# A change to a kernel

A Trainium2 kernel in raw Bass. Each change is traced through the code before it is run; then its result is given, and at the end why.

## The inputs

From the reference program:

~~~python
kernel_name = 'mk_gps_d2_gnn_r8_ed2c9f'
~~~

The reference program's inputs, by name, type and shape:

~~~text
x: float32 [1250, 512]
src: int32 [40000]
dst: int32 [40000]
L0_gnn_gamma: float32 [3, 512]
L0_gnn_beta: float32 [3, 512]
L0_gnn_W: float32 [3, 512, 512]
L0_gnn_b: float32 [3, 512]
L0_mix_Wqkv: float32 [512, 1536]
L0_mix_Wout: float32 [512, 512]
L0_mix_bout: float32 [512]
L0_ffn_gate_w: float32 [16, 512]
L0_ffn_re_w1: float32 [16, 512, 256]
L0_ffn_re_b1: float32 [16, 256]
L0_ffn_re_w2: float32 [16, 256, 512]
L0_ffn_re_b2: float32 [16, 512]
L0_ffn_se_w1: float32 [2, 512, 256]
L0_ffn_se_b1: float32 [2, 256]
L0_ffn_se_w2: float32 [2, 256, 512]
L0_ffn_se_b2: float32 [2, 512]
L1_gnn_W1: float32 [512, 1024]
L1_gnn_a_src1: float32 [4, 256]
L1_gnn_a_dst1: float32 [4, 256]
L1_gnn_b1: float32 [1024]
L1_gnn_W2: float32 [1024, 1024]
L1_gnn_a_src2: float32 [4, 256]
L1_gnn_a_dst2: float32 [4, 256]
L1_gnn_b2: float32 [1024]
L1_gnn_Wfc: float32 [1024, 512]
L1_gnn_bfc: float32 [512]
L1_mix_Wqkv: float32 [1536, 512]
L1_mix_temperature: float32 [8, 1, 1]
L1_mix_Wproj: float32 [512, 512]
L1_mix_bproj: float32 [512]
L1_ffn_gate_w: float32 [512, 16]
L1_ffn_gate_b: float32 [16]
L1_ffn_shared_w1: float32 [512, 768]
L1_ffn_shared_b1: float32 [768]
L1_ffn_shared_w2: float32 [384, 512]
L1_ffn_shared_b2: float32 [512]
L1_ffn_shared_act: float32 [5]
L1_ffn_expert_w1: float32 [16, 512, 768]
L1_ffn_expert_b1: float32 [16, 768]
L1_ffn_expert_w2: float32 [16, 384, 512]
L1_ffn_expert_b2: float32 [16, 512]
L1_ffn_expert_act: float32 [16, 5]
~~~

## The kernel

This version passes the check below. Parts that the changes do not touch are left out, as marked.

~~~python
from contextlib import ExitStack
import concourse.bass as bass
import numpy as np
from concourse import mybir
from concourse.alu_op_type import AluOpType as ALU
ACT = mybir.ActivationFunctionType
AX_X = mybir.AxisListType.X
F32 = mybir.dt.float32
F16 = mybir.dt.float16
BF16 = mybir.dt.bfloat16
I32 = mybir.dt.int32
U16 = mybir.dt.uint16
P = 128
NODES = 1250
TS = 125
NT = NODES // TS
D = 512
KT = D // P
CHUNKS = [(0, 500), (500, 500), (1000, 250)]
# ... lines 20 to 23 left out
GROUP = 4
# ... lines 25 to 32 stand in the diff
    return (top * NODES + NE * (slots - 1)) // slots
HEADS = 4
HC = 256
class Arena:
    def __init__(self, whole, start, end):
        self.whole, self.at, self.end = whole, start, end
    def take(self, words, parts=P):
        a = self.at
        self.at += words
        assert self.at <= self.end, (self.at, self.end)
        return self.whole[0:parts, a:a + words]
# ... lines 44 to 48 left out
    def sem(name):
        taken.append(nc.alloc_semaphore(name=f"{name}_{stage}"))
        return taken[-1]
# ... lines 52 to 59 left out
def bcast_mid(ap, n):
    return ap.unsqueeze(1).to_broadcast([ap.shape[0], n, ap.shape[1]])
def bcast_last(ap, n):
    return ap.unsqueeze(2).to_broadcast([ap.shape[0], ap.shape[1], n])
def stage_setup(nc, st, x):
    with ExitStack() as ctx:
        sem = stage_semaphores(nc, ctx)
        x_loaded, zeroed = sem("x_loaded"), sem("zeroed")
        block = ctx.enter_context(nc.Block())
        @block.sync
        def _(sp):
            sp.dma_start(st.res3, x.rearrange("(t p) d -> p t d", p=TS)).then_inc(x_loaded, 16)
            sp.wait_ge(x_loaded, 16)
# ... lines 73 to 88 stand in the diff
        def _(dve):
# ... lines 90 to 96 left out
def stage_layernorm(nc, st, ar, kept=None):
    stats = ar.take(NT * 6, TS).rearrange("p (t s) -> p t s", s=6)
    moments = ar.take(NT * 2, TS).rearrange("p (t s) -> p t s", s=2)
    std, rstd, shift = (ar.take(NT, TS) for _ in range(3))
    NB = 3 if kept is None else NT
    normed = ar.take(3 * D, TS).rearrange("p (b d) -> p b d", b=3) if kept is None else kept
    with ExitStack() as ctx:
        sem = stage_semaphores(nc, ctx)
# ... lines 105 to 109 left out
        def _(dve):
# ... lines 111 to 116 left out
            dve.reciprocal(rstd, std).then_inc(rstd_ready, 1)
# ... lines 118 to 121 left out
            dve.wait_ge(rstd_ready, 2)
# ... lines 123 to 129 stand in the diff
            for t in range(NT):
# ... lines 131 to 145 left out
def stage_mix(nc, st, ar, wqkv, wout, bout, temperature=None):
# ... lines 147 to 166 left out
        sem = stage_semaphores(nc, ctx)
        w_loaded, wo_loaded, b_loaded, t_loaded, raw_loaded = (
            sem("w_loaded"), sem("wo_loaded"), sem("b_loaded"), sem("t_loaded"),
            [sem(f"raw_loaded{b}") for b in range(RAWS)])
# ... lines 171 to 392 left out
    rows = ar.take(2 * NODES, TS).rearrange("p (b n) -> p b n", b=2)
# ... lines 394 to 397 left out
        sem = stage_semaphores(nc, ctx)
        edges_loaded, nodes_ready, ends_ready = sem("edges_loaded"), sem("nodes_ready"), sem("ends_ready")
        edges_turned, least_ready, step, bound_ready = (
            sem("edges_turned"), sem("least_ready"), sem("step"), sem("bound_ready"))
        iota_ready, zeros_ready, hot_ready, hot_free = (
            sem("iota_ready"), sem("zeros_ready"), sem("hot_ready"), sem("hot_free"))
        rows_summed, rows_copied, rows_turned, counts_placed = (
            sem("rows_summed"), sem("rows_copied"), sem("rows_turned"), sem("counts_placed"))
# ... lines 406 to 570 left out
def stage_graph(nc, st, ar, gamma, beta, weights, bias):
# ... lines 572 to 586 left out
    X = st.turned
    fc = [(f, c) for f in range(KT) for c in range(3)]
    with ExitStack() as ctx:
        sem = stage_semaphores(nc, ctx)
        w_loaded, w_used, par_loaded = sem("w_loaded"), sem("w_used"), sem("par_loaded")
        step, deg_ready, root_ready, diag_ready, row_spread, row_ready = (
            sem("step"), sem("deg_ready"), sem("root_ready"), sem("diag_ready"), sem("row_spread"), sem("row_ready"))
# ... lines 594 to 597 left out
        final_turned, added, par_turned, own_set, own_free = (
            sem("final_turned"), sem("added"), sem("par_turned"), sem("own_set"), sem("own_free"))
# ... lines 600 to 743 left out
    top, shared, shared_weight, swiglu = 4, 2, 0.5, False
    slots, early = P, 3
    ff, blocks, w1_cols = 256, 2, 256
    gate_w, gate_b = "L0_ffn_gate_w", None
    w1, b1, w2, b2 = "L0_ffn_re_w1", "L0_ffn_re_b1", "L0_ffn_re_w2", "L0_ffn_re_b2"
    sw1, sb1, sw2, sb2 = "L0_ffn_se_w1", "L0_ffn_se_b1", "L0_ffn_se_w2", "L0_ffn_se_b2"
class L1_EXPERTS:
    top, shared, shared_weight, swiglu = 2, 1, 1.0, True
    slots, early = P, 1
    ff, blocks, w1_cols = 384, 3, 768
    gate_w, gate_b = "L1_ffn_gate_w", "L1_ffn_gate_b"
    w1, b1, w2, b2 = "L1_ffn_expert_w1", "L1_ffn_expert_b1", "L1_ffn_expert_w2", "L1_ffn_expert_b2"
    sw1, sb1, sw2, sb2 = "L1_ffn_shared_w1", "L1_ffn_shared_b1", "L1_ffn_shared_w2", "L1_ffn_shared_b2"
    act, sact = "L1_ffn_expert_act", "L1_ffn_shared_act"
def load_expert(sp, rt, kind, ins, e):
    if e:
        sp.wait_ge(rt.w1_loaded, 32 * e)
    w1, w2, b1 = rt.slot_parts(rt.ring[:, RING_EXPERTS - 1 - e % RING_EXPERTS, :])
# ... lines 762 to 766 left out
def stage_experts(nc, st, ar, kind, ins, kept, out=None):
    total = NE + kind.shared
    rt = State()
    rt.most_pairs = most_pairs(kind)
    W, F = kind.w1_cols, kind.blocks
    SLOT = KT * W + F * D + W
    rt.ring = ar.whole[:, ar.end - RING_EXPERTS * SLOT:ar.end].rearrange("p (r n) -> p r n", r=RING_EXPERTS)
    rt.slot_parts = lambda slot: (slot[:, 0:KT * W].rearrange("p (k n) -> p k n", k=KT),
                                  slot[:, KT * W:KT * W + F * D].rearrange("p (f n) -> p f n", f=F),
# ... lines 776 to 798 stand in the diff
    combine, bias1, act5, clamps = rt.combine, rt.bias1, rt.act5, rt.clamps
    w1, w2 = rt.shared_w1, rt.shared_w2
    comb = combine.rearrange("p (t e) -> p t e", t=NT)
    gw_rows = ar.take(D, NE)
    gw = ar.take(KT * NE).rearrange("p (k e) -> p k e", k=KT)
# ... lines 804 to 814 stand in the diff
    SLOTS, MAX_PAIRS = kind.slots, rt.most_pairs
    LEVELS = -(-NODES // SLOTS)
    levels = ar.take(LEVELS, TS)
    over = ar.take(NE * LEVELS, TS).rearrange("p (e m) -> p e m", e=NE)
    steps, ends_a, ends_b, base = (ar.take(NE, TS) for _ in range(4))
    step_no, ended = ar.take(2 * MAX_PAIRS, TS), ar.take(2 * MAX_PAIRS * NE, TS)
# ... lines 821 to 824 left out
    slot_f = ar.take(kind.top * NT, TS).rearrange("p (k t) -> p k t", k=kind.top)
# ... lines 826 to 833 stand in the diff
    NU = len(units)
    if SW:
# ... lines 836 to 839 left out
        b1g = bias1.rearrange("p (m x) -> p m x", m=2)
    else:
# ... lines 842 to 847 stand in the diff
        gw_loaded, gb_loaded, b_loaded, act_loaded, gw_turned, gw_placed = (
            sem("gw_loaded"), sem("gb_loaded"), sem("b_loaded"), sem("act_loaded"), sem("gw_turned"), sem("gw_placed"))
        logits_made, logits_placed, logits_ready = sem("logits_made"), sem("logits_placed"), sem("logits_ready")
# ... lines 851 to 860 stand in the diff
        block = ctx.enter_context(nc.Block())
        @block.sync
        def _(sp):
            if kind.gate_b:
                sp.dma_start(gw, ins[kind.gate_w].rearrange("(k p) e -> p k e", p=P)).then_inc(gw_loaded, 16)
                sp.dma_start(gb, ins[kind.gate_b].unsqueeze(0).to_broadcast([TS, NE])).then_inc(gb_loaded, 16)
                sp.dma_start(act5[:, 0:NE * 5].rearrange("p (o x) -> p o x", o=1),
                             ins[kind.act].rearrange("e a -> (e a)").unsqueeze(0).unsqueeze(0)
                             .to_broadcast([P, 1, NE * 5])).then_inc(act_loaded, 16)
                sp.dma_start(act5[:, NE * 5:],
# ... lines 871 to 879 stand in the diff
                sp.dma_start(w1[n], s1[n].rearrange("(k p) n -> p k n", p=P)).then_inc(w1_loaded[n], 16)
            for n in range(kind.shared):
                sp.dma_start(w2[n], s2[n].rearrange("(k p) n -> p k n", p=P)).then_inc(w2_loaded, 16)
# ... lines 883 to 890 stand in the diff
        @block.gpsimd
        def _(pool):
            pool.memset(comb[:, :, NE:total], kind.shared_weight).then_inc(shared_set, 1)
# ... lines 894 to 910 stand in the diff
# ... lines 911 to 921 left out
            for t in range(NT):
                pe.wait_ge(logits_placed, t // 4 + 1)
# ... lines 924 to 930 stand in the diff
                    last = pe.transpose(st.bank[4][:, m * NB:(m + 1) * NB], halves[:, m, :], st.ident[0:NB, 0:NB])
# ... lines 932 to 953 left out
            for t in range(NT):
                c, at = t // 4, (t % 4) * TS
                last = pe.transpose(st.bank[1 + c][0:total, at:at + TS], comb[:, t, :], st.ident[0:TS, 0:TS])
            last.then_inc(comb_turned, 1)
            pe.wait_ge(w2_loaded, 16 * (kind.shared + 2))
# ... lines 959 to 965 stand in the diff
                bank = st.bank[DOWN[t % len(DOWN)]]
                for n in range(kind.shared):
# ... lines 968 to 973 left out
        def _(act):
# ... lines 975 to 993 left out
            for m, (n, c, f) in enumerate(units):
                c0, cn = CHUNKS[c]
                act.wait_ge(up_ready, m + 1)
                if SW:
                    if m == 0:
# ... lines 999 to 1005 stand in the diff
                                   bias=b1g[:, 1, col:col + 1]).then_inc(up_taken, 1)
# ... lines 1007 to 1013 stand in the diff
                    act.nop().then_inc(up_taken, 1)
                    if m == COUNT_AFTER:
                        act.wait_ge(soft, 5)
                        act.activation(logits, logits, ACT.Exp).then_inc(exp_ready, 1)
# ... lines 1018 to 1024 left out
        def find_places(dve):
            done = [0]
            def link(ins):
                done[0] += 1
# ... lines 1029 to 1035 stand in the diff
            for t in range(NT):
                link(dve.tensor_tensor(run[:, t + 1, :], run[:, t, :], per_tile[:, t, :], ALU.add))
# ... lines 1038 to 1045 left out
            link(dve.tensor_scalar(base, base, float(SLOTS), None, ALU.mult))
            link(dve.tensor_tensor(place_f, within, run[:, 0:NT, :], ALU.add))
# ... lines 1048 to 1059 stand in the diff
            link(dve.tensor_copy(rt.expert_of, expert_f))
# ... lines 1061 to 1079 left out
        def _(dve):
# ... lines 1081 to 1105 left out
            dve.tensor_tensor(probs, logits, bcast_last(top1, NE), ALU.subtract).then_inc(step, 1)
            dve.wait_ge(exp_ready, 1)
            dve.tensor_reduce(total_p, probs, AX_X, ALU.add).then_inc(step, 1)
            dve.wait_ge(step, 3)
            dve.reciprocal(total_p, total_p).then_inc(step, 1)
# ... lines 1111 to 1145 stand in the diff
            if SW:
                dve.wait_ge(clamp_step, 5)
# ... lines 1148 to 1156 left out
                def mix(m):
# ... lines 1158 to 1165 left out
                    dve.scalar_tensor_tensor(out=hid[n][:, f, c0:c0 + cn], in0=U, scalar=own[:, 2:3], in1=S,
                                             op0=ALU.add, op1=ALU.mult).then_inc(hid_ready, 1)
                for m in range(NU):
                    clip(m)
# ... lines 1170 to 1176 stand in the diff
                                         op0=ALU.mult, op1=ALU.add).then_inc(down_added, 1)
def stage_attention(nc, st, ar, ins):
    slots_w = ar.take(5 * NT * ONCOL, TS)
    st.slots = slots_w.rearrange("p (s t d) -> p s t d", s=5, t=NT)
    region = ar.take(2 * NT * (NODES // 2))
    rows = ar.take(4 * NODES)
    st.turned = rows.rearrange("p (k n) -> p k n", k=KT)
    spare = ar.take(2 * NODES)
    st.brow = ar.take(HEADS * HC, TS)
    diag = ar.take(8 * TS, TS).rearrange("p (b n) -> p b n", b=2)
    small = [ar.take(NT * HEADS, TS).rearrange("p (t h) -> p t h", t=NT) for _ in range(6)]
    st.top_own, st.top_all, st.top_col, st.top_diag = (
        ar.take(HEADS, TS), ar.take(HEADS, TS), ar.take(1, HEADS), ar.take(HEADS, HEADS))
# ... lines 1190 to 1196 left out
    at = 8 * HEADS * HC
# ... lines 1198 to 1211 left out
        sem = stage_semaphores(nc, ctx)
# ... lines 1213 to 1230 left out
            def turn(t):
                if t >= 2:
                    pe.wait_ge(tile_placed, 2 * (t - 1))
                for k in range(8):
                    last = turn_tile(pe, st, t, k, st.bank[4 + 2 * (t % 2) + k // 4], (k % 4) * TS)
                    if k % 4 == 3:
                        last.then_inc(tile_turned, 1)
# ... lines 1238 to 1300 left out
        sem = stage_semaphores(nc, ctx)
# ... lines 1302 to 1440 left out
        sem = stage_semaphores(nc, ctx)
        w_loaded, b_loaded, res_biased = sem("w_loaded"), sem("b_loaded"), sem("res_biased")
# ... lines 1443 to 1455 left out
            def turn(t):
                if t >= 2:
                    pe.wait_ge(tile_placed, 2 * (t - 1))
                for k in range(8):
                    last = turn_tile(pe, st, t, k, st.bank[4 + 2 * (t % 2) + k // 4], (k % 4) * TS)
                    if k % 4 == 3:
                        last.then_inc(tile_turned, 1)
# ... lines 1463 to 1491 left out
def stage_routed(nc, st, ar, kind, ins, rt, out):
    F, W, SW = kind.blocks, kind.w1_cols, kind.swiglu
    R = RING_EXPERTS
# ... lines 1495 to 1512 stand in the diff
        clamps = rt.clamps.rearrange("p (m x) -> p m x", m=2)
        gate, up, sig = ([ar.take(F * P) for _ in range(2)] for _ in range(3))
    UP = [[0, 1], [2, 3]] if SW else [[0], [2]]
# ... lines 1516 to 1530 stand in the diff
            return eng.value_load(rt.pairs[0:1, 0:1], min_val=1, max_val=rt.most_pairs - 1)
# ... lines 1532 to 1535 left out
        sums = rt.sums
        @block.sync
        def _(sp):
# ... lines 1539 to 1544 left out
            sp.wait_ge(all_added, 1)
            if out is None:
                sp.dma_start(st.res3, sums[1:NODES + 1, :].rearrange("(t p) d -> p t d", p=TS)).then_inc(sums_read, 16)
            else:
                sp.dma_start(out, sums[1:NODES + 1, :]).then_inc(sums_read, 16)
# ... lines 1550 to 1582 stand in the diff
                for b in (1, 0):
                    tile(i, i * 2 + (2 - b), b)
# ... lines 1585 to 1590 stand in the diff
            def turn(g, b, loads):
                pe.wait_ge(rows_loaded[b], loads)
                pe.wait_ge(xt_placed, g + 1)
                for k in range(KT):
                    last = pe.transpose(st.bank[XT][:, k * P:(k + 1) * P], rows[b][:, k * P:(k + 1) * P], st.ident)
                last.then_inc(rows_turned, 1)
# ... lines 1597 to 1627 left out
            more = more_pairs(pe)
# ... lines 1629 to 1639 left out
            turn_hidden(g, 1)
# ... lines 1641 to 1648 stand in the diff
            def squash(g, b):
# ... lines 1650 to 1652 left out
                else:
# ... lines 1654 to 1671 stand in the diff
                for b in (1, 0):
                    g = i * 2 + (2 - b)
# ... lines 1674 to 1703 stand in the diff
                    dve.wait_ge(up_ready, g * PARTS + (h + 1))
# ... lines 1705 to 1707 left out
                own.then_inc(up_biased, 1)
            def swiglu(g, b):
# ... lines 1710 to 1722 left out
                dve.scalar_tensor_tensor(out=hid[b], in0=up[b], scalar=own_act[b][:, 2:3], in1=sig[b],
# ... lines 1724 to 1730 stand in the diff
            if SW:
                swiglu(0, 0)
            more = more_pairs(dve)
            with dve.Fori(0, more) as i:
                for b in (1, 0):
                    g = i * 2 + (2 - b)
                    bias(g, b)
# ... lines 1738 to 1748 stand in the diff
        whole = ctx.enter_context(nc.sbuf_tensor("arena", [P, words], F32))
        st = State()
        st.bank = [ctx.enter_context(nc.psum_tensor(f"bank{i}", [P, 512], F32)) for i in range(8)]
        st.bank = [b[:, :] for b in st.bank]
        held = Arena(whole, 0, DYN)
        st.res3 = held.take(NT * D, TS).rearrange("p (t d) -> p t d", d=D)
# ... lines 1755 to 1771 stand in the diff
        st.counts_words = ar.take(NT * NODES, TS)
        st.counts = st.counts_words.rearrange("p (t n) -> p t n", t=NT)
        st.turned = ar.take(KT * NODES).rearrange("p (k n) -> p k n", k=KT)
# ... lines 1775 to 1779 left out
        st.in_deg, st.out_deg = own.take(NT, TS), own.take(NT, TS)
        stage_adjacency(nc, st, Arena(whole, own.at, words), ins["src"], ins["dst"])
        stage_graph(nc, st, Arena(whole, own.at, words), ins["L0_gnn_gamma"], ins["L0_gnn_beta"],
# ... lines 1783 to 1789 stand in the diff
        own.take(5 * NT * ONCOL + 2 * NT * (NODES // 2))
        st.turned = own.take(KT * NODES).rearrange("p (k n) -> p k n", k=KT)
        free = SplitArena(whole, [(DYN, own.at - KT * NODES), (own.at, words)])
        stage_layernorm(nc, st, Arena(whole, own.at, words))
        stage_mix(nc, st, free, ins["L1_mix_Wqkv"], ins["L1_mix_Wproj"],
                  ins["L1_mix_bproj"], ins["L1_mix_temperature"])
# ... lines 1796 to 1802 stand in the diff
    def __init__(self, whole, ranges):
        self.parts = [Arena(whole, a, b) for a, b in ranges]
    def take(self, words, parts=P):
        for a in self.parts:
            if a.at + words <= a.end:
                return a.take(words, parts)
        raise AssertionError("no room")
# ... lines 1810 to 1822 left out
~~~

## The check

Each version is built for the chip and then run in the instruction-level simulator with its race detector on. The run must end, and the outputs must be finite and agree with the reference within bounds. A version can fail by a data race, a semaphore race, a deadlock, NaN or inf, wrong values, a read of memory that it has not written, or a refusal by the build. The simulator fills memory that was never written with NaN and refuses most reads of bytes that still belong to an earlier tile.

## Change 1, to the kernel above

~~~diff
--- before.py
+++ after.py
@@ -25,8 +25,9 @@
 EPS = 1e-5
 ONCOL = 257
 NE = 16
-ROW = 532
+ROW = D + NE
 RING_EXPERTS = 3
+AHEAD = 4
 def most_pairs(kind):
     return (routed_steps(kind.top, kind.slots) + 1) // 2
 def routed_steps(top, slots):
@@ -73,16 +74,12 @@
         @block.gpsimd
         def _(pool):
             pool.memset(st.ident, 0.0).then_inc(zeroed, 1)
-            pool.memset(st.tri, 0.0).then_inc(zeroed, 1)
             pool.memset(st.before, 0.0).then_inc(zeroed, 1)
-            pool.wait_ge(zeroed, 3)
+            pool.wait_ge(zeroed, 2)
             pool.affine_select(out=st.before, in_=st.before, compare_op=ALU.is_ge, fill=1.0,
                                base=0, pattern=[[-1, TS]], channel_multiplier=1)
             pool.affine_select(out=st.ident, in_=st.ident, compare_op=ALU.not_equal, fill=1.0,
                                base=0, pattern=[[-1, P]], channel_multiplier=1)
-            tri = st.tri.rearrange("p (e j) -> p e j", j=16)
-            pool.affine_select(out=tri, in_=tri, compare_op=ALU.is_ge, fill=1.0,
-                               base=0, pattern=[[-1, 16], [1, 16]], channel_multiplier=0)
             pool.iota(st.iota16, pattern=[[1, NODES]], base=0, channel_multiplier=0,
                       allow_small_or_imprecise_dtypes=True)
         @block.vector
@@ -123,7 +120,7 @@
             for t in range(NT):
                 if t >= NB:
                     dve.wait_ge(turned_ready, t - 2)
-                dve.tensor_scalar(normed[:, t % NB, 0:D], st.res3[:, t, :], rstd[:, t:t + 1],
+                dve.tensor_scalar(normed[:, t % NB, :], st.res3[:, t, :], rstd[:, t:t + 1],
                                   shift[:, t:t + 1], ALU.mult, ALU.add).then_inc(normed_ready, 1)
         @block.tensor
         def _(pe):
@@ -776,23 +773,25 @@
                                   slot[:, KT * W + F * D:SLOT])
     rt.w1_loaded, rt.w2_loaded, rt.sums_set = (
         nc.alloc_semaphore(name=f"{what}_{kind.top}") for what in ("w1_loaded", "w2_loaded", "sums_set"))
-    rt.routed, rt.sums = st.routed[0 if out is None else 1], st.sums
+    rt.table, rt.sums = st.table, st.sums
     rt.combine = ar.take(NT * total, TS)
-    rt.bias1 = ar.take(total * kind.w1_cols // P)
+    rt.bias1 = ar.take(kind.shared * kind.w1_cols // P)
     rt.act5 = ar.take(total * 5) if kind.swiglu else None
     rt.clamps = ar.take(total * 4) if kind.swiglu else None
-    rt.place = ar.take(kind.top * NT, TS).bitcast(I32).rearrange("p (k t) -> p k t", k=kind.top)
+    rt.row_of = ar.take((2 * rt.most_pairs + AHEAD) * 2).bitcast(I32).rearrange("p (g w) -> p g w", w=2)
+    rt.first_rows = ar.take(2).bitcast(I32)
+    rt.gather_rows = [ar.take(ROW) for _ in range(2)]
+    rt.rows_loaded = [nc.alloc_semaphore(name=f"rows_loaded{b}_{kind.top}") for b in range(2)]
     rt.expert_of, rt.ring_of = (ar.take(2 * rt.most_pairs, TS).bitcast(I32) for _ in range(2))
     rt.done_by = ar.take(NE, TS).bitcast(I32)
     rt.landed_by = [ar.take(2 * rt.most_pairs, TS).bitcast(I32) for _ in range(2)]
     rt.pairs = ar.take(1, TS).bitcast(I32)
-    rt.scattered = nc.alloc_semaphore(name=f"scattered_{kind.top}")
     rt.rows = kept
     own = ar if out is None else Arena(ar.whole, *st.counts16_at)
     rt.shared_w1 = [own.take(KT * kind.w1_cols).rearrange("p (k n) -> p k n", k=KT) for _ in range(kind.shared)]
     rt.shared_w2 = [own.take(kind.blocks * D).rearrange("p (f n) -> p f n", f=kind.blocks) for _ in range(kind.shared)]
     stage_front(nc, st, Arena(ar.whole, ar.at, ar.end - kind.early * SLOT), kind, ins, rt)
-    stage_routed(nc, st, SplitArena(ar.whole, [(DYN, DYN + KT * NODES + NT * ROW), (ar.at, ar.end - RING_EXPERTS * SLOT)]),
+    stage_routed(nc, st, SplitArena(ar.whole, [(DYN, DYN + KT * NODES + NT * D), (ar.at, ar.end - RING_EXPERTS * SLOT)]),
                  kind, ins, rt, out)
 def stage_front(nc, st, ar, kind, ins, rt):
     total, F, SW = NE + kind.shared, kind.blocks, kind.swiglu
@@ -804,11 +803,22 @@
     gb = ar.take(NE, TS)
     logits, probs, picked = (ar.take(NT * NE, TS).rearrange("p (t e) -> p t e", t=NT) for _ in range(3))
     top1, total_p = ar.take(NT, TS), ar.take(NT, TS)
-    above, equal = (ar.take(NT * NE * NE, TS).rearrange("p (t e j) -> p t e j", t=NT, e=NE) for _ in range(2))
     comb_t = ar.take(NODES, total)
     logits_t = comb_t[0:NE, :]
     grid = lambda: ar.take(NT * NE, TS).rearrange("p (t e) -> p t e", t=NT)
-    rank, place_f, pick = grid(), grid(), grid()
+    left, place_f, pick, desc = grid(), grid(), grid(), grid()
+    chosen = [grid() for _ in range(kind.top)]
+    best, best_desc = ar.take(NT, TS), ar.take(NT, TS)
+    TILES = 2 * rt.most_pairs
+    lanes = ar.take(P, TS)
+    token = ar.take(2 * NT, TS).rearrange("p (w t) -> p w t", w=2)
+    tile_f, lane_f = (ar.take(kind.top * NT, TS).rearrange("p (k t) -> p k t", k=kind.top) for _ in range(2))
+    is_lane = ar.take(kind.top * NT * P // 2, TS).bitcast(BF16).rearrange("p (k t n) -> p k t n", k=kind.top, t=NT)
+    is_tile = ar.take(NT * TILES, TS).rearrange("p (t n) -> p t n", t=NT)
+    of_tile = ar.take(kind.top * NT * TILES, TS).bitcast(BF16).rearrange("p (k t w n) -> p k t w n", k=kind.top, t=NT, w=2)
+    from_row, to_row, no_token = ar.take(TILES), ar.take(TILES), ar.take(TILES)
+    spare_row = ar.take(1)
+    first_rows = rt.first_rows
     mask_flat = ar.take(NT * NE, TS)
     mask = mask_flat.rearrange("p (t e) -> p t e", t=NT)
     run = ar.take((NT + 1) * NE, TS).rearrange("p (t e) -> p t e", t=NT + 1)
@@ -826,8 +836,8 @@
     b2 = ar.take(D, total)
     brow_w = 2 * P if SW else P
     per = kind.w1_cols // brow_w
-    b1_rows = ar.take(brow_w, total * per)
-    NB = total * per
+    NB = kind.shared * per
+    b1_rows = ar.take(brow_w, NB)
     exps = ar.take(total * 2).rearrange("p (e m) -> p e m", m=2) if SW else None
     hid = [ar.take(F * NODES).rearrange("p (f n) -> p f n", f=F) for _ in range(kind.shared)]
     units = [(n, c, f) for n in range(kind.shared) for c in range(len(CHUNKS)) for f in range(F)]
@@ -842,6 +852,7 @@
         UP = [(1,), (2,), (3,)]
     COUNT_AFTER = 2 if SW else 4
     DOWN = [4, 5, 6, 7]
+    ROWS_AT = 3
     TAKES = len(UP[0])
     with ExitStack() as ctx:
         sem = stage_semaphores(nc, ctx)
@@ -851,10 +862,12 @@
         b1_turned, b1_placed, step, exp_ready, comb_ready = (
             sem("b1_turned"), sem("b1_placed"), sem("step"), sem("exp_ready"), sem("comb_ready"))
         shared_set, comb_turned, comb_placed = sem("shared_set"), sem("comb_turned"), sem("comb_placed")
-        soft, clamp_step, chain = sem("soft"), sem("clamp_step"), sem("chain")
+        soft, clamp_step, chain, ranked = sem("soft"), sem("clamp_step"), sem("chain"), sem("ranked")
         w1_loaded, w2_loaded = [sem(f"w1_loaded{n}") for n in range(kind.shared)], sem("w2_loaded")
-        counted, counts_used, iotas_ready, mask_ready, slots_known = (
-            sem("counted"), sem("counts_used"), sem("iotas_ready"), sem("mask_ready"), sem("slots_known"))
+        counted, counts_used, iotas_ready, mask_ready = (
+            sem("counted"), sem("counts_used"), sem("iotas_ready"), sem("mask_ready"))
+        table_set, marks_ready, rows_found, rows_known, first_copied, knowing = (
+            sem("table_set"), sem("marks_ready"), sem("rows_found"), sem("rows_known"), sem("first_copied"), sem("knowing"))
         up_ready, up_taken, hid_ready = sem("up_ready"), sem("up_taken"), sem("hid_ready")
         gate_ready, up_clipped, sig_ready, mixed = sem("gate_ready"), sem("up_clipped"), sem("sig_ready"), sem("mixed")
         down_ready, down_added = sem("down_ready"), sem("down_added")
@@ -871,9 +884,8 @@
                              ins[kind.sact].unsqueeze(0).to_broadcast([P, 5])).then_inc(act_loaded, 16)
             else:
                 sp.dma_start(gw_rows, ins[kind.gate_w]).then_inc(gw_loaded, 16)
-            sp.dma_start(b1_rows[0:NE * per, :], ins[kind.b1].rearrange("e (f n) -> (e f) n", n=brow_w)).then_inc(b_loaded, 16)
             sb1 = ins[kind.sb1].rearrange("(f n) -> f n", n=brow_w) if SW else ins[kind.sb1].rearrange("e (f n) -> (e f) n", n=brow_w)
-            sp.dma_start(b1_rows[NE * per:NB, :], sb1).then_inc(b_loaded, 16)
+            sp.dma_start(b1_rows, sb1).then_inc(b_loaded, 16)
             s1 = [ins[kind.sw1]] if SW else [ins[kind.sw1][n] for n in range(kind.shared)]
             s2 = [ins[kind.sw2]] if SW else [ins[kind.sw2][n] for n in range(kind.shared)]
             for n in range(kind.shared):
@@ -883,8 +895,12 @@
             sp.dma_start(b2[0:NE, :], ins[kind.b2]).then_inc(w2_loaded, 16)
             sb2 = ins[kind.sb2].unsqueeze(0) if SW else ins[kind.sb2]
             sp.dma_start(b2[NE:total, :], sb2).then_inc(w2_loaded, 16)
+            sp.dma_start(rt.table[1:NODES + 1, 0:D].rearrange("(t p) d -> p t d", p=TS), rt.rows).then_inc(table_set, 16)
             for e in range(kind.early):
                 load_expert(sp, rt, kind, ins, e)
+            sp.wait_ge(comb_ready, 1)
+            sp.dma_start(rt.table[1:NODES + 1, D:ROW].rearrange("(t p) e -> p t e", p=TS),
+                         comb[:, :, 0:NE]).then_inc(table_set, 16)
             for t in range(NT):
                 sp.wait_ge(down_added, t + 1)
                 sp.dma_start(rt.sums[1 + t * TS:1 + (t + 1) * TS, :], st.res3[:, t, :]).then_inc(rt.sums_set, 16)
@@ -894,17 +910,26 @@
             for out, by in ((levels, SLOTS), (step_no, 1), (even, 2)):
                 pool.iota(out, pattern=[[by, out.shape[1]]], base=0, channel_multiplier=0,
                           allow_small_or_imprecise_dtypes=True).then_inc(iotas_ready, 1)
-            pool.iota(rt.rows[:, :, D], pattern=[[TS, NT]], base=1, channel_multiplier=1,
+            pool.iota(lanes, pattern=[[1, P]], base=0, channel_multiplier=0,
                       allow_small_or_imprecise_dtypes=True).then_inc(iotas_ready, 1)
-            pool.wait_ge(iotas_ready, 4)
-            pool.wait_ge(slots_known, 1)
-            pool.wait_ge(st.routed_zeroed, 16 * len(st.made_rows))
-            for k in range(kind.top):
-                for t in range(NT):
-                    pool.indirect_dma_start(
-                        out=rt.routed, out_offset=bass.IndirectOffsetOnAxis(
-                            ap=rt.place[:, k, t:t + 1].bitcast(mybir.dt.uint32), axis=0),
-                        in_=rt.rows[:, t, :], in_offset=None).then_inc(rt.scattered, 16)
+            pool.iota(desc, pattern=[[0, NT], [-1, NE]], base=NE, channel_multiplier=0,
+                      allow_small_or_imprecise_dtypes=True).then_inc(iotas_ready, 1)
+            pool.iota(token[:, 0, :], pattern=[[1, NT]], base=1, channel_multiplier=0,
+                      allow_small_or_imprecise_dtypes=True).then_inc(iotas_ready, 1)
+            pool.iota(token[:, 1, :], pattern=[[0, NT]], base=0, channel_multiplier=1,
+                      allow_small_or_imprecise_dtypes=True).then_inc(iotas_ready, 1)
+            pool.iota(spare_row, pattern=[[0, 1]], base=NODES + 1, channel_multiplier=1,
+                      allow_small_or_imprecise_dtypes=True).then_inc(iotas_ready, 1)
+            pool.wait_ge(rows_known, 1)
+            pool.wait_ge(table_set, 32)
+            for b in range(2):
+                pool.tensor_copy(first_rows[:, b:b + 1], rt.row_of[:, b, 1:2]).then_inc(first_copied, 1)
+            pool.wait_ge(first_copied, 2)
+            for b in range(2):
+                pool.indirect_dma_start(
+                    out=rt.gather_rows[b], out_offset=None, in_=rt.table,
+                    in_offset=bass.IndirectOffsetOnAxis(ap=first_rows[:, b:b + 1].bitcast(mybir.dt.uint32), axis=0)
+                    ).then_inc(rt.rows_loaded[b], 16)
         @block.tensor
         def _(pe):
             pe.wait_ge(gw_loaded, 16)
@@ -924,7 +949,7 @@
                 last = pe.transpose(st.bank[0][0:TS, t * NE:(t + 1) * NE], logits_t[:, t * TS:(t + 1) * TS],
                                     st.ident[0:NE, 0:NE])
             last.then_inc(logits_ready, 1)
-            pe.wait_ge(b_loaded, 32)
+            pe.wait_ge(b_loaded, 16)
             if SW:
                 halves = b1_rows.rearrange("p (n m) -> p m n", m=2)
                 for m in range(2):
@@ -959,7 +984,17 @@
             pe.wait_ge(counts_used, 1)
             pe.wait_ge(b1_placed, 1)
             pe.wait_ge(comb_placed, 3)
-            for t in range(NT):
+            def find_rows():
+                pe.wait_ge(marks_ready, 1)
+                for k in range(kind.top):
+                    for t in range(NT):
+                        last = pe.matmul(st.bank[0][:, 0:2 * TILES], is_lane[:, k, t, :],
+                                         of_tile[:, k, t].rearrange("p w n -> p (w n)"),
+                                         start=(k == 0 and t == 0), stop=(k == kind.top - 1 and t == NT - 1))
+                last.then_inc(rows_found, 1)
+            for t in range(NT):
+                if t == ROWS_AT:
+                    find_rows()
                 pe.wait_ge(hid_ready, NU - F * (2 - t // 4))
                 if t >= len(DOWN):
                     pe.wait_ge(down_added, t - len(DOWN) + 1)
@@ -999,7 +1034,7 @@
                         act.wait_ge(act_loaded, 32)
                     if m >= RING:
                         act.wait_ge(hid_ready, m - RING + 1)
-                    col = NE * F + f
+                    col = f
                     act.activation(gate[:, m % RING, 0:cn], st.bank[UP[m % 2][0]][:, 0:cn], ACT.Identity,
                                    bias=b1g[:, 0, col:col + 1]).then_inc(up_taken, 1)
                     act.activation(up[:, m % RING, 0:cn], st.bank[UP[m % 2][1]][:, 0:cn], ACT.Identity,
@@ -1007,7 +1042,7 @@
                     if m >= RING - 1:
                         sigmoid(m - RING + 1)
                 else:
-                    col = (NE + n) * F + f
+                    col = n * F + f
                     act.activation(hid[n][:, f, c0:c0 + cn], st.bank[UP[m % 3][0]][:, 0:cn], ACT.Gelu,
                                    bias=bias1[:, col:col + 1]).then_inc(hid_ready, 1)
                     act.wait_ge(hid_ready, m + 1)
@@ -1029,7 +1064,6 @@
                 ins.then_inc(chain, 1)
                 dve.wait_ge(chain, done[0])
             dve.wait_ge(counted, 1)
-            dve.wait_ge(iotas_ready, 4)
             per_tile = st.bank[7][0:TS, 0:NT * NE].rearrange("p (t e) -> p t e", t=NT)
             within = st.bank[6][0:TS, 0:NT * NE].rearrange("p (t e) -> p t e", t=NT)
             link(dve.memset(run[:, 0, :], 0.0))
@@ -1048,12 +1082,18 @@
             dve.nop().then_inc(counts_used, 1)
             link(dve.tensor_tensor(place_f, place_f, bcast_mid(base, NT), ALU.add))
             for k in range(kind.top):
-                link(dve.scalar_tensor_tensor(out=pick, in0=rank, scalar=float(k), in1=place_f,
-                                              op0=ALU.is_equal, op1=ALU.mult))
+                link(dve.tensor_tensor(pick, chosen[k], place_f, ALU.mult))
                 link(dve.tensor_reduce(slot_f[:, k, :], pick, AX_X, ALU.add))
-            link(dve.tensor_copy(rt.place, slot_f))
-            link(dve.tensor_copy(rt.rows[:, :, D + 1:D + 1 + NE], comb[:, :, 0:NE]))
-            dve.nop().then_inc(slots_known, 1)
+            link(dve.tensor_scalar(tile_f, slot_f, 1.0 / P, 8388608.0 - 0.5 + 0.5 / P, ALU.mult, ALU.add))
+            link(dve.tensor_scalar(tile_f, tile_f, -8388608.0, None, ALU.add))
+            link(dve.scalar_tensor_tensor(out=lane_f, in0=tile_f, scalar=-float(P), in1=slot_f,
+                                          op0=ALU.mult, op1=ALU.add))
+            for k in range(kind.top):
+                link(dve.tensor_tensor(is_lane[:, k], bcast_mid(lanes, NT), bcast_last(lane_f[:, k, :], P), ALU.is_equal))
+                link(dve.tensor_tensor(is_tile, bcast_mid(step_no, NT), bcast_last(tile_f[:, k, :], TILES), ALU.is_equal))
+                for w in range(2):
+                    link(dve.tensor_tensor(of_tile[:, k, :, w, :], is_tile, bcast_last(token[:, w, :], TILES), ALU.mult))
+            dve.nop().then_inc(marks_ready, 1)
             link(dve.tensor_tensor(ended, bcast_last(step_no, NE), bcast_mid(ends, 2 * MAX_PAIRS), ALU.is_ge))
             link(dve.tensor_reduce(expert_f, ended, AX_X, ALU.add))
             link(dve.tensor_scalar(expert_f, expert_f, float(NE - 1), None, ALU.min))
@@ -1111,35 +1151,38 @@
             dve.wait_ge(step, 4)
             dve.tensor_tensor(probs, probs, bcast_last(total_p, NE), ALU.mult).then_inc(step, 1)
             dve.wait_ge(step, 5)
-            this = probs.unsqueeze(3).to_broadcast([TS, NT, NE, NE])
-            that = probs.unsqueeze(2).to_broadcast([TS, NT, NE, NE])
-            dve.tensor_tensor(above, that, this, ALU.is_gt).then_inc(step, 1)
-            dve.tensor_tensor(equal, that, this, ALU.is_equal).then_inc(step, 1)
-            dve.wait_ge(step, 7)
-            tri = st.tri.rearrange("p (e j) -> p e j", j=NE).unsqueeze(1).to_broadcast([TS, NT, NE, NE])
-            dve.tensor_tensor(equal, equal, tri, ALU.mult).then_inc(step, 1)
-            dve.wait_ge(step, 8)
-            dve.tensor_tensor(above, above, equal, ALU.add).then_inc(step, 1)
-            dve.wait_ge(step, 9)
-            dve.tensor_reduce(rank, above, AX_X, ALU.add).then_inc(step, 1)
-            dve.wait_ge(step, 10)
-            dve.tensor_scalar(mask, rank, float(kind.top), None, ALU.is_lt).then_inc(mask_ready, 1)
-            dve.tensor_scalar(picked, rank, float(kind.top), None, ALU.is_lt).then_inc(soft, 1)
+            dve.wait_ge(iotas_ready, 8)
+            turns = [0]
+            def turn(ins):
+                turns[0] += 1
+                ins.then_inc(ranked, 1)
+                dve.wait_ge(ranked, turns[0])
+            for k in range(kind.top):
+                now = left if k else probs
+                turn(dve.tensor_reduce(best, now, AX_X, ALU.max))
+                if k == 0:
+                    turn(dve.tensor_copy(top1, best))
+                turn(dve.tensor_tensor(pick, now, bcast_last(best, NE), ALU.is_equal))
+                turn(dve.tensor_tensor(pick, pick, desc, ALU.mult))
+                turn(dve.tensor_reduce(best_desc, pick, AX_X, ALU.max))
+                turn(dve.tensor_tensor(chosen[k], pick, bcast_last(best_desc, NE), ALU.is_equal))
+                turn(dve.scalar_tensor_tensor(out=left, in0=chosen[k], scalar=-4.0, in1=now,
+                                              op0=ALU.mult, op1=ALU.add))
+            dve.tensor_scalar(mask, left, -1.0, None, ALU.is_lt).then_inc(mask_ready, 1)
+            dve.tensor_scalar(picked, left, -1.0, None, ALU.is_lt).then_inc(soft, 1)
             if SW:
                 dve.wait_ge(soft, 2)
                 dve.tensor_tensor(picked, picked, probs, ALU.mult).then_inc(soft, 1)
                 dve.wait_ge(soft, 3)
             else:
-                dve.tensor_reduce(top1, probs, AX_X, ALU.max).then_inc(soft, 1)
-                dve.wait_ge(soft, 3)
-                dve.tensor_tensor(logits, probs, bcast_last(top1, NE), ALU.subtract).then_inc(soft, 2)
+                dve.tensor_tensor(logits, probs, bcast_last(top1, NE), ALU.subtract).then_inc(soft, 3)
                 dve.wait_ge(exp_ready, 2)
                 dve.tensor_tensor(picked, picked, logits, ALU.mult).then_inc(soft, 1)
                 dve.wait_ge(soft, 6)
             dve.tensor_reduce(total_p, picked, AX_X, ALU.add).then_inc(step, 1)
-            dve.wait_ge(step, 11)
+            dve.wait_ge(step, 6)
             dve.reciprocal(total_p, total_p).then_inc(step, 1)
-            dve.wait_ge(step, 12)
+            dve.wait_ge(step, 7)
             dve.tensor_tensor(comb[:, :, 0:NE], picked, bcast_last(total_p, NE), ALU.mult).then_inc(comb_ready, 1)
             dve.wait_ge(comb_ready, 1)
             find_places(dve)
@@ -1170,7 +1213,28 @@
                     if m >= 1:
                         mix(m - 1)
                 mix(NU - 1)
-            for t in range(NT):
+            def know_rows():
+                found = st.bank[0][:, 0:2 * TILES].rearrange("p (w n) -> p w n", w=2)
+                dve.wait_ge(rows_found, 1)
+                known = [0]
+                def link(ins):
+                    known[0] += 1
+                    ins.then_inc(knowing, 1)
+                    dve.wait_ge(knowing, known[0])
+                link(dve.tensor_scalar(no_token, found[:, 0, :], 0.5, None, ALU.is_lt))
+                link(dve.tensor_scalar(from_row, found[:, 0, :], float(TS), 1.0 - TS, ALU.mult, ALU.add))
+                link(dve.tensor_tensor(from_row, from_row, found[:, 1, :], ALU.add))
+                link(dve.tensor_scalar(from_row, from_row, 0.0, None, ALU.max))
+                link(dve.scalar_tensor_tensor(out=to_row, in0=no_token, scalar=spare_row, in1=from_row,
+                                              op0=ALU.mult, op1=ALU.add))
+                link(dve.memset(rt.row_of[:, 0:AHEAD, 0:1], 0))
+                link(dve.memset(rt.row_of[:, TILES:TILES + AHEAD, 1:2], 0))
+                link(dve.tensor_copy(rt.row_of[:, AHEAD:AHEAD + TILES, 0], to_row))
+                link(dve.tensor_copy(rt.row_of[:, 0:TILES, 1], from_row))
+                dve.nop().then_inc(rows_known, 1)
+            for t in range(NT):
+                if t == ROWS_AT + 2:
+                    know_rows()
                 dve.wait_ge(down_ready, t + 1)
                 dve.scalar_tensor_tensor(out=st.res3[:, t, :], in0=st.bank[DOWN[t % len(DOWN)]][0:TS, :],
                                          scalar=kind.shared_weight, in1=st.res3[:, t, :],
@@ -1495,18 +1559,16 @@
     TILES = 2 * rt.most_pairs
     PARTS = 2 if SW else 1
     WP = W // PARTS
-    rows = [ar.take(ROW) for _ in range(2)]
+    rows, rows_loaded = rt.gather_rows, rt.rows_loaded
     xt = [ar.take(KT * P).rearrange("p (k n) -> p k n", k=KT) for _ in range(2)]
     W2_AT, B1_AT = KT * W, KT * W + F * D
     biased = [ar.take(W) for _ in range(2)]
+    first_rows = rt.first_rows
     hid = [ar.take(F * P) for _ in range(2)]
     ht = [ar.take(F * P).rearrange("p (f n) -> p f n", f=F) for _ in range(2)]
     y = [ar.take(D) for _ in range(2)]
-    spare_row = ar.take(1)
-    taken_by = ar.take(1)
-    to_row = ar.take(TILES + 2).bitcast(I32)
-    weight = ar.take(TILES + 2)
-    own_row = [ar.take(1).bitcast(I32) for _ in range(2)]
+    weight = ar.take(TILES)
+    own_row = [ar.take(2).bitcast(I32) for _ in range(2)]
     if SW:
         own_act = [ar.take(5) for _ in range(2)]
         own_clamp = [ar.take(4).rearrange("p (m a) -> p m a", m=2) for _ in range(2)]
@@ -1516,15 +1578,14 @@
     HT, XT, DOWN = 4, 5, [6, 7]
     with ExitStack() as ctx:
         sem = stage_semaphores(nc, ctx)
-        rows_loaded = [sem("rows_loaded_even"), sem("rows_loaded_odd")]
         w1_loaded, w2_loaded, sums_read = rt.w1_loaded, rt.w2_loaded, sem("sums_read")
-        rows_turned, xt_placed, row_known = sem("rows_turned"), sem("xt_placed"), sem("row_known")
-        spare_set, up_ready, up_biased, hid_ready = sem("spare_set"), sem("up_ready"), sem("up_biased"), sem("hid_ready")
+        rows_turned, xt_placed, rows_used = sem("rows_turned"), sem("xt_placed"), sem("rows_used")
+        up_ready, up_biased, hid_ready = sem("up_ready"), sem("up_biased"), sem("hid_ready")
         hid_turned, ht_placed, down_ready, y_made = (
             sem("hid_turned"), sem("ht_placed"), sem("down_ready"), sem("y_made"))
         own_set, clipped, sig_ready, mixed = sem("own_set"), sem("clipped"), sem("sig_ready"), sem("mixed")
-        row_copied, all_added = sem("row_copied"), sem("all_added")
-        loads_over, add_begun = sem("loads_over"), sem("add_begun")
+        row_copied, all_added, first_copied = sem("row_copied"), sem("all_added"), sem("first_copied")
+        add_begun, gather_begun = sem("add_begun"), sem("gather_begun")
         landed = [nc.alloc_semaphore(name=f"landed{b}_{kind.top}") for b in range(2)]
         block = ctx.enter_context(nc.Block())
         def more_pairs(eng):
@@ -1550,33 +1611,49 @@
             sp.wait_ge(sums_read, 16)
         @block.gpsimd
         def _(pool):
-            pool.iota(spare_row, pattern=[[0, 1]], base=NODES + 1, channel_multiplier=1,
-                      allow_small_or_imprecise_dtypes=True).then_inc(spare_set, 1)
-            pool.wait_ge(rt.sums_set, 16 * NT)
-            def know_row(g, b, column):
-                pool.wait_ge(row_known, g + 1)
-                pool.tensor_copy(own_row[b], column).then_inc(row_copied, 1)
+            def know_row(b, pair):
+                pool.tensor_copy(own_row[b], pair).then_inc(row_copied, 1)
+            def gather(g, b):
+                pool.wait_ge(rows_used, g + 3)
+                pool.wait_ge(row_copied, g + 2)
+                pool.nop().then_inc(gather_begun, 1)
+                pool.indirect_dma_start(
+                    out=rows[b], out_offset=None, in_=rt.table,
+                    in_offset=bass.IndirectOffsetOnAxis(ap=own_row[b][:, 1:2].bitcast(mybir.dt.uint32), axis=0)
+                    ).then_inc(rows_loaded[b], 16)
             def add_rows(g, b):
                 pool.wait_ge(y_made, g + 3)
-                pool.wait_ge(row_copied, g + 2)
                 pool.nop().then_inc(add_begun, 1)
                 pool.indirect_dma_start(
-                    out=sums, out_offset=bass.IndirectOffsetOnAxis(ap=own_row[b].bitcast(mybir.dt.uint32), axis=0),
+                    out=sums, out_offset=bass.IndirectOffsetOnAxis(ap=own_row[b][:, 0:1].bitcast(mybir.dt.uint32), axis=0),
                     in_=y[b], in_offset=None, compute_op=ALU.add).then_inc(landed[b], 16)
             def tile(i, g, b):
                 earlier = [pool.value_load(rt.landed_by[odd][0:1, bass.ds(g, 1)], min_val=16, max_val=16 * TILES)
                            for odd in range(2)]
+                pool.wait_ge(rows_loaded[b], i * 16 + (48 - 16 * b))
                 pool.wait_ge(landed[b], i * 16 + (16 - 16 * b))
-                know_row(g, b, to_row[:, bass.ds(g, 1)])
+                know_row(b, rt.row_of[:, bass.ds(g + AHEAD, 1), :].rearrange("p a w -> p (a w)"))
+                gather(g, b)
                 for odd in range(2):
                     pool.wait_ge(landed[odd], earlier[odd])
                 add_rows(g, b)
             pool.nop().then_inc(row_copied, 1)
-            know_row(0, 0, to_row[:, 0:1])
-            add_rows(0, 0)
-            know_row(1, 1, to_row[:, 1:2])
-            pool.wait_ge(landed[0], 16)
-            add_rows(1, 1)
+            for b in range(2):
+                pool.wait_ge(rows_loaded[b], 16)
+                pool.tensor_copy(first_rows[:, b:b + 1], rt.row_of[:, 2 + b, 1:2]).then_inc(first_copied, 1)
+                pool.wait_ge(first_copied, b + 1)
+                pool.wait_ge(rows_used, b + 1)
+                pool.indirect_dma_start(
+                    out=rows[b], out_offset=None, in_=rt.table,
+                    in_offset=bass.IndirectOffsetOnAxis(ap=first_rows[:, b:b + 1].bitcast(mybir.dt.uint32), axis=0)
+                    ).then_inc(rows_loaded[b], 16)
+            pool.wait_ge(rt.sums_set, 16 * NT)
+            for g in range(2):
+                know_row(g, rt.row_of[:, g + AHEAD, :])
+                gather(g, g)
+                if g:
+                    pool.wait_ge(landed[0], 16)
+                add_rows(g, g)
             tile(0, 2, 0)
             more = more_pairs(pool)
             with pool.Fori(1, more) as i:
@@ -1585,6 +1662,7 @@
             tile(more, more * 2 + 1, 1)
             for b in range(2):
                 pool.wait_ge(landed[b], more * 16 + 16)
+                pool.wait_ge(rows_loaded[b], more * 16 + 48)
             pool.nop().then_inc(all_added, 1)
         @block.tensor
         def _(pe):
@@ -1641,8 +1719,6 @@
             bring_down(g, 1)
         @block.scalar
         def _(act):
-            def load(g, b):
-                act.dma_start(rows[b], rt.routed[bass.ds(g * P, P), :]).then_inc(rows_loaded[b], 16)
             def place_hidden(g, b):
                 act.wait_ge(hid_turned, g + 1)
                 act.copy(ht[b].rearrange("p f n -> p (f n)"), st.bank[HT][:, 0:F * P]).then_inc(ht_placed, 1)
@@ -1654,18 +1730,12 @@
                     act.wait_ge(up_biased, g + 3)
                     act.activation(hid[b], biased[b], ACT.Gelu).then_inc(hid_ready, 1)
             def weigh(g, b):
-                act.wait_ge(row_known, g + 1)
+                act.wait_ge(rows_used, g + 1)
                 act.wait_ge(row_copied, g + 2)
                 act.wait_ge(down_ready, g + 2)
                 act.activation(y[b], st.bank[DOWN[b]], ACT.Copy, scale=weight[:, bass.ds(g, 1)]).then_inc(y_made, 1)
-            act.wait_ge(rt.scattered, 16 * kind.top * NT)
-            load(0, 0)
-            load(1, 1)
             act.nop().then_inc(ht_placed, 1)
             act.nop().then_inc(y_made, 2)
-            for b in range(2):
-                act.wait_ge(row_known, b + 1)
-                load(2 + b, b)
             squash(0, 0)
             more = more_pairs(act)
             with act.Fori(0, more) as i:
@@ -1674,30 +1744,19 @@
                     place_hidden(g - 1, 1 - b)
                     squash(g, b)
                     weigh(g - 1, 1 - b)
-                    act.wait_ge(row_known, g + 2)
-                    load(g + 3, 1 - b)
             g = more * 2 + 1
             place_hidden(g - 1, 0)
             squash(g, 1)
             weigh(g - 1, 0)
             place_hidden(g, 1)
             weigh(g, 1)
-            for b in range(2):
-                act.wait_ge(rows_loaded[b], more * 16 + 32)
-                act.nop().then_inc(loads_over, 1)
         @block.vector
         def _(dve):
             def place(g, b):
                 e = expert_of(dve, g)
                 dve.wait_ge(rows_turned, g + 1)
                 dve.tensor_copy(xt[b].rearrange("p k n -> p (k n)"), st.bank[XT]).then_inc(xt_placed, 1)
-                token = rows[b][:, D:D + 1]
-                if not (isinstance(g, int) and g == 0):
-                    dve.wait_ge(row_known, g)
-                dve.tensor_scalar(taken_by, token, 0.0, spare_row, ALU.is_equal, ALU.mult).then_inc(own_set, 1)
-                dve.tensor_copy(weight[:, bass.ds(g, 1)], rows[b][:, bass.ds(e + (D + 1), 1)])
-                dve.wait_ge(own_set, g + 1)
-                dve.tensor_tensor(to_row[:, bass.ds(g, 1)], taken_by, token, ALU.add).then_inc(row_known, 1)
+                dve.tensor_copy(weight[:, bass.ds(g, 1)], rows[b][:, bass.ds(e + D, 1)]).then_inc(rows_used, 1)
             def bias(g, b):
                 r = ring_of(dve, g)
                 for h in range(PARTS):
@@ -1724,7 +1783,6 @@
                                          op0=ALU.add, op1=ALU.mult).then_inc(hid_ready, 1)
             dve.nop().then_inc(xt_placed, 1)
             dve.nop().then_inc(up_biased, 2)
-            dve.wait_ge(spare_set, 1)
             place(0, 0)
             place(1, 1)
             bias(0, 0)
@@ -1738,11 +1796,13 @@
                     place(g + 1, 1 - b)
                     if SW:
                         swiglu(g, b)
+            for _ in range(2):
+                dve.nop().then_inc(rows_used, 1)
             g = more * 2 + 1
             bias(g, 1)
             if SW:
                 swiglu(g, 1)
-DYN = 12790
+DYN = 12534
 def build(nc, ins, out):
     with ExitStack() as ctx:
         words = 53200
@@ -1755,17 +1815,16 @@
         st.ident = held.take(P)
         st.ones = held.take(P)
         st.blockmask = held.take(P)
-        st.tri = held.take(256, TS)
         st.eps, st.eps6 = held.take(1), held.take(1)
         st.inv = held.take(2, TS)
         st.iota16 = held.take(NODES // 2, EC).bitcast(F16)
         st.counts16_at = (held.at, held.at + NT * NODES // 2)
         st.counts16 = held.take(NT * NODES // 2, TS).bitcast(U16).rearrange("p (t n) -> p t n", t=NT)
         st.before = held.take(TS, TS)
-        st.routed = [nc.dram_tensor(f"routed_rows{n}", (P * (most_pairs(kind) * 2 + 2), ROW), F32, kind="Internal").ap()
-                     for n, kind in enumerate((L0_EXPERTS, L1_EXPERTS))]
-        st.sums = nc.dram_tensor("token_sums", (P * (-(-(NODES + 1 + P) // P)), D), F32, kind="Internal").ap()
-        st.made_rows = [(made, ROW) for made in st.routed] + [(st.sums, D)]
+        TABLE = P * (-(-(NODES + 1 + P) // P))
+        st.table = nc.dram_tensor("token_rows", (TABLE, ROW), F32, kind="Internal").ap()
+        st.sums = nc.dram_tensor("token_sums", (TABLE, D), F32, kind="Internal").ap()
+        st.made_rows = [(st.table, ROW), (st.sums, D)]
         st.routed_zeroed = nc.alloc_semaphore(name="routed_zeroed")
         stage_setup(nc, st, ins["x"])
         ar = Arena(whole, DYN, words)
@@ -1783,7 +1842,7 @@
                     ins["L0_gnn_W"], ins["L0_gnn_b"])
         ar = Arena(whole, DYN, words)
         st.turned = ar.take(KT * NODES).rearrange("p (k n) -> p k n", k=KT)
-        kept = ar.take(NT * ROW, TS).rearrange("p (t d) -> p t d", t=NT)
+        kept = ar.take(NT * D, TS).rearrange("p (t d) -> p t d", t=NT)
         stage_layernorm(nc, st, Arena(whole, ar.at, words), kept)
         stage_experts(nc, st, Arena(whole, ar.at, words), L0_EXPERTS, ins, kept)
         own = Arena(whole, DYN, words)
@@ -1796,7 +1855,7 @@
         stage_attention(nc, st, Arena(whole, DYN, words), ins)
         ar = Arena(whole, DYN, words)
         st.turned = ar.take(KT * NODES).rearrange("p (k n) -> p k n", k=KT)
-        kept = ar.take(NT * ROW, TS).rearrange("p (t d) -> p t d", t=NT)
+        kept = ar.take(NT * D, TS).rearrange("p (t d) -> p t d", t=NT)
         stage_layernorm(nc, st, Arena(whole, ar.at, words), kept)
         stage_experts(nc, st, Arena(whole, ar.at, words), L1_EXPERTS, ins, kept, out)
 class SplitArena:
~~~

### Trace

1. The hunks in order:
- Constants: `ROW = D + NE` = 528, `AHEAD = 4`.
- Setup: `tri` goes, and `zeroed` is awaited at 2.
- Layernorm writes all of `normed`, and `kept` shrinks to NT*D.
- `stage_experts`: the scattered DRAM buffer becomes `rt.table`. `row_of`, `first_rows`, `gather_rows` and `rows_loaded` are new; `place` and `scattered` go.
- `stage_front` buffers: `chosen`, `desc`, `lanes`, `token`, `is_lane`, `is_tile`, `of_tile`, `from_row`, `to_row`.
- Front SP: one bias load, two table writes on `table_set`.
- Front Pool: iotas, then the first two gathers.
- Front PE: `b_loaded` at 16, and `find_rows` into bank 0 at t = 3.
- Front ACT: bias columns now start at 0.
- Front DVE: the top-k by turns, the tile/lane split and marks, and `know_rows` at t = 5.
- `stage_routed`: gathers move to Pool; `rows_used` replaces `row_known`.
- Build: `DYN` = 12534, two DRAM tensors.

2. Setup. Two memsets raise `zeroed` to 2 and Pool waits for 2. `DYN` falls by 256, the size of `tri`. The only printed readers of `tri` leave with it.

3. Sizes. L0: `routed_steps` = (4*1250 + 16*127)//128 = 7032//128 = 54, `most_pairs` = 27, TILES = 54. L1: 4532//128 = 35, `most_pairs` = 18, TILES = 36. The matmul output is 108 or 72 fp32 columns of bank 0, inside 2 KiB. TABLE = 128*ceil(1379/128) = 1408 rows, and the highest spare row is 1251 + 127 = 1378, in bounds.

4. Iotas. Pool increments `iotas_ready` three times in the loop, then for `lanes`, `desc`, the two halves of `token` and `spare_row`: 3 + 5 = 8. DVE waits `iotas_ready, 8` before the first `desc` read, and that also covers the removed wait in `find_places`.

5. Top-k. For each k: `best` is the maximum, `pick` marks the equals, and multiplication by `desc` (16..1) followed by a maximum selects the lowest index. Others give 0 or a smaller number, so `chosen[k]` has one 1. `left` drops by 4, and `mask` is `left < -1`; probabilities lie in 0..1, so exactly `top` entries pass. For k = 1, `left` is input and output of the same elementwise op, aligned. The `soft` count without SW: 1 + 3 = 4, and ACT waits `soft, 5`. Does that starve? Lines 1081 to 1105 and 975 to 993 are partly hidden. Before, the sum was picked 1, top1 1, logits 2, with DVE waiting 3 after two printed increments, so one hidden increment comes earlier. Now 1 + 1 + 3 = 5, the old total, and the final one makes 6. `step` stands at 5, then 6, 7, matching its waits.

6. Slot numbering. `before[p, j]` is 1 where p - j < 0, so a token counts only earlier tokens, and `run[:, 0, :]` is 0. The place within an expert therefore starts at 0. The old code loaded tile g from `rt.routed[bass.ds(g * P, P)]`, so tile 0 holds slots 0..127. The lines that form `base` are partly omitted, but that load fixes the zero-based numbering of the places.

7. The tile/lane split:
`tensor_scalar(tile_f, slot_f, 1.0 / P, 8388608.0 - 0.5 + 0.5 / P, ALU.mult, ALU.add)` and then `-8388608.0`. The intention is a floor by rounding at 2^23. Is the sum always at or above 2^23, where fp32 spacing is 1? The Trainium skill's Vector engine page gives fp32 compute and fp32 immediates.
- Slot 0: 0 + 8388607.5039. That lies below 2^23, where the spacing is 0.5, so the stored value is 8388607.5. Subtraction gives tile_f = -0.5, not 0.
- Slot 31: 0.2422 + 8388607.5 = 8388607.742, nearest 8388607.5, again -0.5.
- Slot 32: 8388607.75 is a tie and goes to the even 8388608, tile 0. Slots 32..127 are correct.
- Slot 129: 1.0078 + 8388607.5 = 8388608.508, rounds to 8388609, tile 1, correct.
- Slot 128: the immediate rounds to 8388607.5, losing the 0.5/P, and the sum 8388608.5 is a tie to the even 8388608, tile 0, with lane 128. Slot 256 ties to 8388610, tile 2, correct. So the first slot of each odd tile fails too.
Even an exact intermediate leaves slots 0..31 wrong, since `tile_f` is stored as fp32 between the two instructions.

8. Does anything repair -0.5? `lane_f` = 64 + slot, which matches lanes 64..95. `is_tile` compares `step_no` (0, 1, 2, ...) with -0.5 and gets all zeros, so both halves of `of_tile` are zero. The matmul leaves lanes 0..31 of tile 0 at 0. `know_rows` makes `no_token` = 1, `from_row` = max(-124, 0) = 0 and `to_row` = a spare row. Those lanes gather row 0 and add to a spare row. For slot 128, lane 128 equals none of `lanes` 0..127, so that token disappears as well. The 32 first tokens of expert 0 thus lose that expert's contribution, in L0 and again in L1. All results stay finite.

9. The other row arithmetic: found 0 = t+1 and found 1 = p give 125(t+1) - 124 + p = 1 + 125t + p, the table row. Values up to 124 are exact in bf16. Each correctly marked (lane, tile) has one token.

10. Gathers. `rows_loaded[b]`: front 16, second 32, `gather(g, g)` 48. `tile(0, 2, 0)` needs 48 and raises it to 64; tile 3 needs 48, tile 4 needs 64. The end reaches more*16 + 48 for both. `gather` at g fetches tile g+4 after `rows_used` g+3, so tile g+2 has been placed. The last g = 2*more+1 needs 2*more+4: 2*more+2 places plus two nops. The highest index is TILES-1+4, the last entry of `row_of`, zeroed by the memset.

11. `own_row[b]` is rewritten after `rows_loaded[b]` and `landed[b]`, and read after `row_copied` g+2. `weigh(1)` needs `row_copied` 3, which needs place(2); DVE reaches that after `bias(1)`. No cycle shows.

12. The removed wait on `routed_zeroed`: the new table write on SP has no printed wait for the zeroing, and neither had the old SP write of `rt.sums`. The issue and any other wait on `routed_zeroed` are among the omitted lines, so no finding rests on them. Whether bank 0 is still being read when `find_rows` begins in L1 also depends on omitted lines.

13. Weighing. The certain fault on every schedule is the floor by 2^23, which drops slots 0..31 and the first slot of each odd tile. The possible zeroing race cannot be shown. The forecast is finite but wrong values, with the bounds of the check as the remaining doubt.

Verdict before the run: it gives wrong values (chance of passing: 13 in 100).

### Result

The version failed with a semaphore race.

~~~text
SemaphoreRace: DVE (I-5884) increments semaphore 239:rows_used_4570 from 48 to 49 and is not ordered after Pool (I-4980)'s wait for it >= 47, which can be met by DVE (I-5812) (incremented it to 47) and also by this update: on hardware the wait may pass after either.
~~~

## Trying a fix

Pool's wait for `rows_used` >= 47 is that of `gather` at g = 44. DVE's 48 to 49 fits the first closing nop: with `more` = 23, `place` makes 48 increments on its `weight` copies. A nop runs on the sequencer and does not wait for those copies, so the added pair `dve.nop().then_inc(rows_used, 1)` can land early and release a gather over rows still being read. DVE must first wait for all `more * 2 + 2` completions; doing so there covers Pool's and ACT's waits alike. One increment of two then leaves no order between nops to prove. The other added nops follow waits on their work. Step 7's floor is a separate fault: 8388607.5 loses slots 0..31. The subtraction needs its own exact value, then rounding at 12582912.

~~~diff
--- before.py
+++ after.py
@@ -1085,6 +1085,7 @@
                 link(dve.tensor_tensor(pick, chosen[k], place_f, ALU.mult))
                 link(dve.tensor_reduce(slot_f[:, k, :], pick, AX_X, ALU.add))
-            link(dve.tensor_scalar(tile_f, slot_f, 1.0 / P, 8388608.0 - 0.5 + 0.5 / P, ALU.mult, ALU.add))
-            link(dve.tensor_scalar(tile_f, tile_f, -8388608.0, None, ALU.add))
+            link(dve.tensor_scalar(tile_f, slot_f, 1.0 / P, -0.5 + 0.5 / P, ALU.mult, ALU.add))
+            link(dve.tensor_scalar(tile_f, tile_f, 12582912.0, None, ALU.add))
+            link(dve.tensor_scalar(tile_f, tile_f, -12582912.0, None, ALU.add))
             link(dve.scalar_tensor_tensor(out=lane_f, in0=tile_f, scalar=-float(P), in1=slot_f,
                                           op0=ALU.mult, op1=ALU.add))
@@ -1797,6 +1798,6 @@
                     if SW:
                         swiglu(g, b)
-            for _ in range(2):
-                dve.nop().then_inc(rows_used, 1)
+            dve.wait_ge(rows_used, more * 2 + 2)
+            dve.nop().then_inc(rows_used, 2)
             g = more * 2 + 1
             bias(g, 1)
~~~

The closing increment now follows all 48 counted ones, so no earlier wait can be met by it out of order, and 48 + 2 = 50 still meets the last gather's g + 3. The DVE wait needs only its own copies, so it adds no cycle. The floor maps slots 0 and 127 to 0 and 128 to 1, and `link` counts its extra step. What remains is L1, which the stopped run may not have reached, with its partly hidden bank uses. Chance of passing: 74 in 100.

The patched version passed the check.

The run confirms that with both hunks in, the race is gone and the outputs agree; the patched version was not run on a chip. The wait cures the race; it gives up DVE passing its last copies before they complete. The floor hunk follows step 7's arithmetic, but no run tested it alone, so "a separate fault" is shown on paper only. The merged increment was not tested alone either.

## Why change 1 failed

The deciding rule is on the PSUM page of the Trainium skill: a nop runs on the sequencer, which waits only for earlier instructions to be dispatched, not to complete. Before the change, `row_known` rose only by `tensor_tensor` instructions of `place`, with no nop beside them.

A chip can be harmed: with `place(46)` counted, one early nop makes the value that `gather(45, 1)` awaits. Its DMA may then overwrite `rows[1]` while `place(47)` still copies the weight. `weigh` of that tile stays safe, because its wait on `down_ready` follows `bias(47, 1)`, which DVE runs after that copy. The window is narrow.

The trace in hindsight. Step 10 failed. It counted "2*more+2 places plus two nops" and took the sum as sufficient, without asking when a nop's increment fires. The printed `.then_inc(rows_used, 1)` on the `tensor_copy` in `place`, followed by bare nops on the same semaphore with no wait between, was there to be seen.

The forecast that steps 8 and 13 built on step 7 did not come about, since the run stopped at the race. The fp32 arithmetic stands on the printed lines, but part of the forming of `base` is not printed. The patched version changes the floor together with the race, so its pass does not show that the old floor fails the check. Forecasting wrong values from that fault assumed that the lost contributions exceed bounds that are nowhere stated numerically. Step 13 ranked it above the semaphore question, which was never raised.

To carry over. When a nop tops up a semaphore that earlier engine instructions of the same queue also increment, check that the nop is ordered after those increments, or after the waits that they are meant to meet. A wait on their full count before the nop gives the first order, and program order in the queue alone does not. A correct total does not show that each wait is met by the intended increment.
